# A change to a kernel

A Trainium2 kernel in Tile for eight cores. Each change is traced through the code before it is run; then its result is given, and at the end why.

## The inputs

From the reference program:

~~~python
kernel_name = 'mk_adj_preln_d2_adj_r2_d45499'
_drawn_inputs = setup_float32
def setup_float32(seed: int=0):
    np.random.seed(seed)
    _w = jnp.asarray
    def _rec_inputs():
        import jax
        import jax.numpy as jnp
        _gk = jax.random.key(0)
        x = -8.776e-05 + 1 * jax.random.normal(jax.random.fold_in(_gk, 1), (10000, 128), jnp.float32)
        _a = jax.random.bernoulli(jax.random.fold_in(_gk, 2), 0.0016, (10000, 10000))
        _a = jnp.logical_or(_a, jnp.eye(10000, dtype=bool))
        _af = _a.astype(jnp.float32)
        _af = _af * jax.random.uniform(jax.random.fold_in(_gk, 3), (10000, 10000), jnp.float32, 0.05, 1)
        adj = _af
        return (x, adj)
    x, adj = _rec_inputs()
    def _L0_gnn_setup():
        import jax, jax.numpy as jnp
        import numpy as np
        N_USER = 10000
        N_ITEM = 10000
        HID = 128
        key = jax.random.key(0)
        k1, k2, k3, k4, k5, k6, k7 = jax.random.split(key, 7)
        scale = 1.0 / np.sqrt(HID)
        return {'user_feat': jax.random.normal(k1, (N_USER, HID), dtype=jnp.float32), 'item_feat': jax.random.normal(k2, (N_ITEM, HID), dtype=jnp.float32), 'adj': jax.random.uniform(k3, (N_USER, N_ITEM), dtype=jnp.float32), 'W_item': jax.random.uniform(k4, (HID, HID), dtype=jnp.float32, minval=-scale, maxval=scale), 'b_item': jax.random.uniform(k5, (HID,), dtype=jnp.float32, minval=-scale, maxval=scale), 'W_user': jax.random.uniform(k6, (HID, HID), dtype=jnp.float32, minval=-scale, maxval=scale), 'b_user': jax.random.uniform(k7, (HID,), dtype=jnp.float32, minval=-scale, maxval=scale)}
    _L0_gnn_all = _L0_gnn_setup()
    _L0_gnn_in = {k: v for k, v in _L0_gnn_all.items() if k in ('item_feat', 'W_item', 'b_item', 'W_user', 'b_user')}
    del _L0_gnn_all
    def _L1_gnn_setup():
        import jax, jax.numpy as jnp
        import numpy as np
        key = jax.random.key(0)
        k1, k2, k3, k4 = jax.random.split(key, 4)
        N, F_in, F_out = (4096, 128, 128)
        x = jax.random.normal(k1, (N, F_in), dtype=jnp.float32)
        adj = jax.random.uniform(k2, (N, N), dtype=jnp.float32)
        lim = 1.0 / np.sqrt(F_in)
        W = jax.random.uniform(k3, (F_out, F_in), dtype=jnp.float32, minval=-lim, maxval=lim)
        b = jax.random.uniform(k4, (F_out,), dtype=jnp.float32, minval=-lim, maxval=lim)
        return {'x': x, 'adj': adj, 'W': W, 'b': b}
    _L1_gnn_all = _L1_gnn_setup()
    _L1_gnn_in = {k: v for k, v in _L1_gnn_all.items() if k in ('W', 'b')}
    del _L1_gnn_all
    return {'x': x, 'adj': adj, 'L0_gnn_item_feat': _L0_gnn_in['item_feat'], 'L0_gnn_W_item': _L0_gnn_in['W_item'], 'L0_gnn_b_item': _L0_gnn_in['b_item'], 'L0_gnn_W_user': _L0_gnn_in['W_user'], 'L0_gnn_b_user': _L0_gnn_in['b_user'], 'L1_gnn_W': _L1_gnn_in['W'], 'L1_gnn_b': _L1_gnn_in['b']}
def setup_float32(seed=0):
    import zlib
    import numpy as np
    out = dict(_drawn_inputs(seed))
    spreads = {}
    factors = {}
    for name, (base, spread) in spreads.items():
        noise = np.random.default_rng([zlib.crc32(name.encode()), seed]).standard_normal(out[name].shape)
        drawn = base * np.exp(spread * noise) if base else spread * noise
        out[name] = jnp.asarray(drawn.astype(out[name].dtype))
    for name, factor in factors.items():
        out[name] = (out[name] * factor).astype(out[name].dtype)
    return out
def setup_inputs():
    return {k: jnp.asarray(v).astype(jnp.bfloat16) for k, v in setup_float32(0).items()}
~~~

## The kernel

This version passes the check below.

~~~python
from concourse import mybir
BF16 = mybir.dt.bfloat16
F32 = mybir.dt.float32
U32 = mybir.dt.uint32
ACT = mybir.ActivationFunctionType
ALU = mybir.AluOpType
N = 10000
F = 128
RP = 1250
G = 10
BASE = [128 * g for g in range(9)] + [RP - 128]
EPS = 1e-5
GROUPS = [list(range(8))]
def input_shard_spec():
    rows = ("core_a", "core_b", "hbm")
    return {"x": (rows, None), "adj": (rows, None)}
def kernel(tc, ins, outs):
    nc = tc.nc
    x, adj, item = ins["x"], ins["adj"], ins["L0_gnn_item_feat"]
    out = outs[0]
    from concourse.masks import make_identity
    n_res = 6
    order = list(range(G))
    res = order[G - n_res:]
    dropped = order[: G - n_res]
    mine = [nc.dram_tensor(f"mine{g}", [16, 8 * F], BF16) for g in range(G)]
    chunks = [res, dropped]
    with (
        tc.sbuf_pool(name="const", bufs=1) as cp,
        tc.sbuf_pool(name="adjp", bufs=n_res) as ap_,
        tc.sbuf_pool(name="stage", bufs=3) as sp,
        tc.sbuf_pool(name="work", bufs=2) as wp,
        tc.psum_pool(name="acc0", bufs=2) as pa0,
        tc.psum_pool(name="acc1", bufs=1) as pa1,
        tc.psum_pool(name="psm", bufs=1) as psm,
    ):
        ident = cp.tile([128, 128], BF16, name="ident")
        make_identity(nc, ident[:])
        wT = {}
        for wn in ("L0_gnn_W_item", "L0_gnn_W_user", "L1_gnn_W"):
            w = wp.tile([128, 128], BF16, name="wld")
            nc.scalar.dma_start(out=w[:], in_=ins[wn][:, :])
            pt = psm.tile([128, 128], BF16, name="ptr")
            nc.tensor.transpose(pt[:], w[:], ident[:])
            t = cp.tile([128, 128], BF16, name=f"T{wn}")
            nc.scalar.copy(t[:], pt[:])
            wT[wn] = t
        bias = {}
        for bn in ("L0_gnn_b_item", "L0_gnn_b_user", "L1_gnn_b"):
            t = cp.tile([128, F], BF16, name=f"B{bn}")
            nc.scalar.dma_start(out=t[:], in_=ins[bn].rearrange("(o f) -> o f", o=1)[:, :].to_broadcast([128, F]))
            bias[bn] = t
        epst = cp.tile([128, 1], F32, name="epst")
        nc.vector.memset(epst[:], EPS)
        zero = cp.tile([16, 8 * F], BF16, name="zero")
        nc.vector.memset(zero[:], 0.0)
        nc.scalar.dma_start(out=mine[9][:, :], in_=zero[:])
        itm = cp.tile([128, 80, F + 2], BF16, name="itm")
        nc.gpsimd.memset(itm[:, 72:80, :], 0.0)
        nc.gpsimd.memset(itm[:, :, F:F + 2], 1.0)
        iv = item.rearrange("(r o) f -> r o f", r=8)
        for g in range(G):
            k = 8 if g < 9 else 6
            st = wp.tile([128, 8, F], BF16, name="istage")
            nc.scalar.dma_start(
                out=st[:, 0:k, :],
                in_=iv[:, 128 * g:128 * g + 16 * k, :].rearrange("r (c k) f -> (r c) k f", k=k) if False else
                iv[:, 128 * g:128 * g + 16 * k, :].rearrange("r (c k) f -> r c (k f)", k=k),
            )
            nc.scalar.copy(itm[:, 8 * g:8 * g + k, 0:F], st[:, 0:k, :])
        for r in range(8):
            nc.scalar.dma_start(out=itm[16 * r + 15:16 * r + 16, 78:80, 0:F],
                                in_=iv[r:r + 1, 1248:1250, :])
        sup = cp.tile([128, 80, F], BF16, name="sup")
        xt = cp.tile([128, G, F], BF16, name="xt")
        for g in range(G):
            nc.scalar.dma_start(out=xt[:, g, :], in_=x[BASE[g]:BASE[g] + 128, :])
        hx = cp.tile([128, G, F], F32, name="hx")
        dis = cp.tile([128, G], F32, name="dis")
        def layernorm_relu(src, dst):
            st = wp.tile([128, 6], F32, name="bst")
            nc.vector.bn_stats(st[:], src)
            mv = wp.tile([128, 2], F32, name="bmv")
            nc.vector.bn_aggr(mv[:], st[:])
            sd = wp.tile([128, 1], F32, name="bsd")
            nc.scalar.activation(sd[:], mv[:, 1:2], ACT.Sqrt, bias=epst[:])
            rs = wp.tile([128, 1], F32, name="brs")
            nc.vector.reciprocal(rs[:], sd[:])
            nm = wp.tile([128, 1], F32, name="bnm")
            nc.vector.scalar_tensor_tensor(nm[:], mv[:, 0:1], -1.0, rs[:], ALU.mult, ALU.mult)
            nc.scalar.activation(dst, src, ACT.Relu, bias=nm[:], scale=rs[:])
        def transposed(src):
            pt = psm.tile([128, 128], BF16, name="ptr")
            nc.tensor.transpose(pt[:], src, ident[:])
            t = wp.tile([128, 128], BF16, name="trs")
            nc.scalar.copy(t[:], pt[:])
            return t
        for g in range(G):
            hr = wp.tile([128, F], BF16, name="hr")
            layernorm_relu(xt[:, g, :], hr[:])
            hT = transposed(hr[:])
            py = psm.tile([128, F], F32, name="py")
            nc.tensor.matmul(py[:], hT[:], wT["L0_gnn_W_user"][:], start=True, stop=True)
            nc.vector.tensor_tensor(hx[:, g, :], py[:], bias["L0_gnn_b_user"][:], ALU.add)
        def load_group(g):
            a = ap_.tile([128, 40, 128], U32, name="adjT")
            av = adj[BASE[g]:BASE[g] + 128, :].rearrange("(b r) (q c) -> b q r c", b=4, q=4)
            for b in range(4):
                s = sp.tile([128, 2500], BF16, name="stg")
                for q in range(4):
                    nc.sync.dma_start(out=s[32 * q:32 * q + 32, :], in_=av[b, q])
                s32 = s[:].bitcast(U32).rearrange("p (s u) -> p s u", s=2)
                nc.vector.transpose(
                    a[:, 0:36, 32 * b:32 * b + 32],
                    s32[:, :, 0:576].rearrange("p s (g c t) -> p g t s c", g=9, c=16, t=4))
                nc.vector.transpose(
                    a[:, 36:39, 32 * b:32 * b + 32],
                    s32[:, :, 576:624].rearrange("p s (c t) -> p t s c", t=3))
                nc.vector.transpose(
                    a[:, 39, 32 * b:32 * b + 32],
                    s32[:, :, 579:625:3])
            return a[:].bitcast(BF16).rearrange("p k (m e) -> p k m e", e=2)
        acc1 = [pa1.tile([128, 4, F], F32, name=f"accb{i}") for i in range(3)]
        adjT = {}
        with tc.collective(replica_groups=GROUPS, shared_outs=[sup[:]], sems=G) as cc:
            for g in order:
                aT = load_group(g)
                if g in res:
                    adjT[g] = aT
                acc = pa0.tile([128, F + 1], F32, name="acc")
                for k in range(80):
                    nc.tensor.matmul(acc[:], aT[:, k // 2, :, k % 2], itm[:, k, 0:F + 1],
                                     start=(k == 0), stop=(k == 79))
                ag = wp.tile([128, F], BF16, name="ag")
                nc.scalar.copy(ag[:], acc[:, 0:F])
                rsum = wp.tile([128, 1], F32, name="rsum")
                nc.vector.tensor_copy(rsum[:], acc[:, F:F + 1])
                deg = wp.tile([128, 1], F32, name="deg")
                nc.vector.tensor_scalar(deg[:], rsum[:], 1.0, None, ALU.add)
                isz = wp.tile([128, 1], F32, name="isz")
                nc.vector.tensor_scalar(isz[:], deg[:], 0.0, None, ALU.is_equal)
                dsf = wp.tile([128, 1], F32, name="dsf")
                nc.vector.tensor_tensor(dsf[:], deg[:], isz[:], ALU.add)
                dsq = wp.tile([128, 1], F32, name="dsq")
                nc.scalar.activation(dsq[:], dsf[:], ACT.Sqrt)
                drc = wp.tile([128, 1], F32, name="drc")
                nc.vector.reciprocal(drc[:], dsq[:])
                dneg = wp.tile([128, 1], F32, name="dneg")
                nc.vector.scalar_tensor_tensor(dneg[:], isz[:], -1.0, drc[:], ALU.mult, ALU.mult)
                nc.vector.tensor_tensor(dis[:, g:g + 1], drc[:], dneg[:], ALU.add)
                agT = transposed(ag[:])
                py = psm.tile([128, F], F32, name="py")
                nc.tensor.matmul(py[:], agT[:], wT["L0_gnn_W_item"][:], start=True, stop=True)
                pre = wp.tile([128, F], F32, name="pre")
                nc.vector.scalar_tensor_tensor(pre[:], bias["L0_gnn_b_item"][:], rsum[:], hx[:, g, :],
                                               ALU.mult, ALU.add)
                y = wp.tile([128, F], F32, name="y")
                nc.vector.tensor_tensor(y[:], py[:], pre[:], ALU.add)
                x1 = wp.tile([128, F], F32, name="x1")
                nc.vector.scalar_tensor_tensor(x1[:], y[:], 0.0, xt[:, g, :], ALU.max, ALU.add)
                hr = wp.tile([128, F], BF16, name="hr")
                layernorm_relu(x1[:], hr[:])
                hT = transposed(hr[:])
                ps = psm.tile([128, F], F32, name="py")
                nc.tensor.matmul(ps[:], hT[:], wT["L1_gnn_W"][:], start=True, stop=True)
                sb = wp.tile([128, F], F32, name="sb")
                nc.vector.tensor_tensor(sb[:], ps[:], bias["L1_gnn_b"][:], ALU.add)
                sd = wp.tile([128, F], BF16, name="sd")
                nc.vector.tensor_scalar(sd[:], sb[:], dis[:, g:g + 1], None, ALU.mult)
                nc.vector.scalar_tensor_tensor(hx[:, g, :], sd[:], dis[:, g:g + 1], x1[:], ALU.mult, ALU.add)
                if g < 9:
                    nc.scalar.dma_start(out=mine[g][:, :].rearrange("c (k f) -> (c k) f", k=8), in_=sd[:])
                else:
                    nc.scalar.dma_start(out=mine[g][:, 0:6 * F].rearrange("c (k f) -> c k f", k=6), in_=sd[30:126, :])
                    nc.scalar.dma_start(out=mine[g][15, 6 * F:8 * F].rearrange("(k f) -> k f", k=2), in_=sd[126:128, :])
                dst = sup[:, 8 * g:8 * g + 8, :].rearrange("p k f -> p (k f)")
                inc = cc.remote_dma_broadcast_einops(dst, mine[g][:, :], remote_sem=cc.sems[g],
                                                     repeat="R c f -> S (R c) f")
                cc.wait_inc(cc.sems[g], inc, acquire=[dst])
        slot = {g: (acc1[i // 4], i % 4) for i, g in enumerate(res + dropped)}
        opened = set()
        def l1(g, aT, cols):
            bank, j = slot[g]
            for c in cols:
                for k in range(8 * c, 8 * c + 8):
                    first = id(bank) not in opened
                    opened.add(id(bank))
                    nc.tensor.matmul(bank[:, j, :], aT[:, k // 2, :, k % 2], sup[:, k, :],
                                     start=first, stop=(k == 79), skip_group_check=True)
        for c in range(G):
            for g in res:
                l1(g, adjT[g], [c])
        fin = {}
        def finish(g):
            bank, j = slot[g]
            fo = wp.tile([128, F], BF16, name="fo")
            nc.vector.scalar_tensor_tensor(fo[:], bank[:, j, :], dis[:, g:g + 1], hx[:, g, :], ALU.mult, ALU.add)
            lo = 30 if g == 9 else 0
            n = 128 - lo
            a = off[g]
            nc.sync.dma_start(out=mo[cid[g]][a:a + n, :], in_=fo[lo:128, :])
        off, cid, mo, go = {}, {}, {}, {}
        for i, ch in enumerate(chunks):
            a = 0
            for g in ch:
                off[g], cid[g] = a, i
                a += 98 if g == 9 else 128
            mo[i] = nc.dram_tensor(f"mo{i}", [a, F], BF16)
            go[i] = nc.dram_tensor(f"go{i}", [8, a, F], BF16)
        ov = out.rearrange("(r n) f -> r n f", r=8)
        def ship(i):
            n = mo[i].shape[0]
            with tc.collective(replica_groups=GROUPS, shared_outs=[go[i][:, :, :]], sems=1) as cc:
                inc = cc.remote_dma_broadcast_einops(
                    go[i].flatten() if False else go[i][:, :, :].rearrange("r n f -> (r n f)"),
                    mo[i][:, :].rearrange("n f -> (n f)"),
                    remote_sem=cc.sems[0], repeat="R c -> S (R c)")
                cc.wait_inc(cc.sems[0], inc, acquire=[go[i][:, :, :]])
            g0 = chunks[i][0]
            b0 = 128 * g0
            nc.sync.dma_start(out=ov[:, b0:b0 + n, :], in_=go[i][:, :, :])
        for g in res:
            finish(g)
        ship(0)
        for g in dropped:
            aT = load_group(g)
            l1(g, aT, range(G))
        for g in dropped:
            finish(g)
        ship(1)
~~~

## The check

Each version is built for the chip and then run in the instruction-level simulator with its race detector on. The run must end, and the outputs must be finite and agree with the reference within bounds. A version can fail by a data race, a semaphore race, a deadlock, NaN or inf, wrong values, a read of memory that it has not written, or a refusal by the build. The simulator fills memory that was never written with NaN and refuses most reads of bytes that still belong to an earlier tile. Tile gives a tile its slot at its first write; tiles of one tag take their slots in the order in which the code first writes them, while other ready work may be reordered; a deadlock over slots is found when the kernel is built.

## Change 1, to the kernel above

~~~diff
--- before.py
+++ after.py
@@ -1,230 +1,292 @@
+import contextlib
 from concourse import mybir
+from concourse.masks import make_identity
 BF16 = mybir.dt.bfloat16
 F32 = mybir.dt.float32
 U32 = mybir.dt.uint32
 ACT = mybir.ActivationFunctionType
 ALU = mybir.AluOpType
-N = 10000
 F = 128
 RP = 1250
 G = 10
-BASE = [128 * g for g in range(9)] + [RP - 128]
+NROW = [128] * 9 + [98]
+NK = [8] * 9 + [7]
 EPS = 1e-5
 GROUPS = [list(range(8))]
+BANKS = [[0, 1, 2, 3], [4, 5, 6, 7], [8, 9]]
+SHIPS = [[0, 1], [2, 3], [4, 5], [6, 7], [8], [9]]
+CHUNKS = [(0, 1), (2, 3), (4,), (5, 6), (7, 8), (9,)]
+N_BIG = 23
+N_SMALL = 14
 def input_shard_spec():
     rows = ("core_a", "core_b", "hbm")
     return {"x": (rows, None), "adj": (rows, None)}
 def kernel(tc, ins, outs):
     nc = tc.nc
     x, adj, item = ins["x"], ins["adj"], ins["L0_gnn_item_feat"]
-    out = outs[0]
-    from concourse.masks import make_identity
-    n_res = 6
-    order = list(range(G))
-    res = order[G - n_res:]
-    dropped = order[: G - n_res]
-    mine = [nc.dram_tensor(f"mine{g}", [16, 8 * F], BF16) for g in range(G)]
-    chunks = [res, dropped]
+    ov = outs[0].rearrange("(r n) f -> r n f", r=8)
+    mine = [nc.dram_tensor(f"mine{g}", [16, NK[g] * F], BF16) for g in range(G)]
+    nout = [sum(NROW[g] for g in b) for b in SHIPS]
+    mo = [nc.dram_tensor(f"mo{i}", [n, F], BF16) for i, n in enumerate(nout)]
+    go = [nc.dram_tensor(f"go{i}", [8, n, F], BF16) for i, n in enumerate(nout)]
     with (
         tc.sbuf_pool(name="const", bufs=1) as cp,
-        tc.sbuf_pool(name="adjp", bufs=n_res) as ap_,
+        tc.sbuf_pool(name="adjb", bufs=N_BIG) as apb,
+        tc.sbuf_pool(name="adjs", bufs=N_SMALL) as aps,
         tc.sbuf_pool(name="stage", bufs=3) as sp,
         tc.sbuf_pool(name="work", bufs=2) as wp,
         tc.psum_pool(name="acc0", bufs=2) as pa0,
         tc.psum_pool(name="acc1", bufs=1) as pa1,
         tc.psum_pool(name="psm", bufs=1) as psm,
     ):
-        ident = cp.tile([128, 128], BF16, name="ident")
-        make_identity(nc, ident[:])
-        wT = {}
-        for wn in ("L0_gnn_W_item", "L0_gnn_W_user", "L1_gnn_W"):
-            w = wp.tile([128, 128], BF16, name="wld")
-            nc.scalar.dma_start(out=w[:], in_=ins[wn][:, :])
-            pt = psm.tile([128, 128], BF16, name="ptr")
-            nc.tensor.transpose(pt[:], w[:], ident[:])
-            t = cp.tile([128, 128], BF16, name=f"T{wn}")
-            nc.scalar.copy(t[:], pt[:])
-            wT[wn] = t
-        bias = {}
-        for bn in ("L0_gnn_b_item", "L0_gnn_b_user", "L1_gnn_b"):
-            t = cp.tile([128, F], BF16, name=f"B{bn}")
-            nc.scalar.dma_start(out=t[:], in_=ins[bn].rearrange("(o f) -> o f", o=1)[:, :].to_broadcast([128, F]))
-            bias[bn] = t
-        epst = cp.tile([128, 1], F32, name="epst")
-        nc.vector.memset(epst[:], EPS)
-        zero = cp.tile([16, 8 * F], BF16, name="zero")
-        nc.vector.memset(zero[:], 0.0)
-        nc.scalar.dma_start(out=mine[9][:, :], in_=zero[:])
-        itm = cp.tile([128, 80, F + 2], BF16, name="itm")
-        nc.gpsimd.memset(itm[:, 72:80, :], 0.0)
-        nc.gpsimd.memset(itm[:, :, F:F + 2], 1.0)
-        iv = item.rearrange("(r o) f -> r o f", r=8)
-        for g in range(G):
-            k = 8 if g < 9 else 6
-            st = wp.tile([128, 8, F], BF16, name="istage")
-            nc.scalar.dma_start(
-                out=st[:, 0:k, :],
-                in_=iv[:, 128 * g:128 * g + 16 * k, :].rearrange("r (c k) f -> (r c) k f", k=k) if False else
-                iv[:, 128 * g:128 * g + 16 * k, :].rearrange("r (c k) f -> r c (k f)", k=k),
-            )
-            nc.scalar.copy(itm[:, 8 * g:8 * g + k, 0:F], st[:, 0:k, :])
-        for r in range(8):
-            nc.scalar.dma_start(out=itm[16 * r + 15:16 * r + 16, 78:80, 0:F],
-                                in_=iv[r:r + 1, 1248:1250, :])
-        sup = cp.tile([128, 80, F], BF16, name="sup")
-        xt = cp.tile([128, G, F], BF16, name="xt")
-        for g in range(G):
-            nc.scalar.dma_start(out=xt[:, g, :], in_=x[BASE[g]:BASE[g] + 128, :])
-        hx = cp.tile([128, G, F], F32, name="hx")
-        dis = cp.tile([128, G], F32, name="dis")
-        def layernorm_relu(src, dst):
-            st = wp.tile([128, 6], F32, name="bst")
-            nc.vector.bn_stats(st[:], src)
-            mv = wp.tile([128, 2], F32, name="bmv")
-            nc.vector.bn_aggr(mv[:], st[:])
-            sd = wp.tile([128, 1], F32, name="bsd")
-            nc.scalar.activation(sd[:], mv[:, 1:2], ACT.Sqrt, bias=epst[:])
-            rs = wp.tile([128, 1], F32, name="brs")
-            nc.vector.reciprocal(rs[:], sd[:])
-            nm = wp.tile([128, 1], F32, name="bnm")
-            nc.vector.scalar_tensor_tensor(nm[:], mv[:, 0:1], -1.0, rs[:], ALU.mult, ALU.mult)
-            nc.scalar.activation(dst, src, ACT.Relu, bias=nm[:], scale=rs[:])
-        def transposed(src):
-            pt = psm.tile([128, 128], BF16, name="ptr")
-            nc.tensor.transpose(pt[:], src, ident[:])
-            t = wp.tile([128, 128], BF16, name="trs")
-            nc.scalar.copy(t[:], pt[:])
-            return t
-        for g in range(G):
-            hr = wp.tile([128, F], BF16, name="hr")
-            layernorm_relu(xt[:, g, :], hr[:])
-            hT = transposed(hr[:])
-            py = psm.tile([128, F], F32, name="py")
-            nc.tensor.matmul(py[:], hT[:], wT["L0_gnn_W_user"][:], start=True, stop=True)
-            nc.vector.tensor_tensor(hx[:, g, :], py[:], bias["L0_gnn_b_user"][:], ALU.add)
-        def load_group(g):
-            a = ap_.tile([128, 40, 128], U32, name="adjT")
-            av = adj[BASE[g]:BASE[g] + 128, :].rearrange("(b r) (q c) -> b q r c", b=4, q=4)
-            for b in range(4):
-                s = sp.tile([128, 2500], BF16, name="stg")
-                for q in range(4):
-                    nc.sync.dma_start(out=s[32 * q:32 * q + 32, :], in_=av[b, q])
-                s32 = s[:].bitcast(U32).rearrange("p (s u) -> p s u", s=2)
-                nc.vector.transpose(
-                    a[:, 0:36, 32 * b:32 * b + 32],
-                    s32[:, :, 0:576].rearrange("p s (g c t) -> p g t s c", g=9, c=16, t=4))
-                nc.vector.transpose(
-                    a[:, 36:39, 32 * b:32 * b + 32],
-                    s32[:, :, 576:624].rearrange("p s (c t) -> p t s c", t=3))
-                nc.vector.transpose(
-                    a[:, 39, 32 * b:32 * b + 32],
-                    s32[:, :, 579:625:3])
-            return a[:].bitcast(BF16).rearrange("p k (m e) -> p k m e", e=2)
-        acc1 = [pa1.tile([128, 4, F], F32, name=f"accb{i}") for i in range(3)]
-        adjT = {}
-        with tc.collective(replica_groups=GROUPS, shared_outs=[sup[:]], sems=G) as cc:
-            for g in order:
-                aT = load_group(g)
-                if g in res:
-                    adjT[g] = aT
+        sup = cp.tile([128, 79, F], BF16, name="sup")
+        itm = cp.tile([128, 79, F + 2], BF16, name="itm")
+        with contextlib.ExitStack() as es:
+            es.enter_context(tc.manual_schedule())
+            def load(g, h):
+                t = sp.tile([128, 2, 2500], BF16, name="stg")
+                base = 128 * g + 64 * h
+                n = min(64, RP - base)
+                if n == 64:
+                    av = adj[base:base + 64, :].rearrange("(b r) (q c) -> q r b c", b=2, q=4)
+                    for q in range(4):
+                        nc.sync.dma_start(out=t[32 * q:32 * q + 32, :, :], in_=av[q])
+                else:
+                    nc.gpsimd.memset(t[:, 1, :].bitcast(U32), 0)
+                    av = adj[base:base + 32, :].rearrange("r (q c) -> q r c", q=4)
+                    aw = adj[base + 32:base + n, :].rearrange("r (q c) -> q r c", q=4)
+                    for q in range(4):
+                        nc.sync.dma_start(out=t[32 * q:32 * q + n - 32, 1, :], in_=aw[q])
+                    for q in range(4):
+                        nc.sync.dma_start(out=t[32 * q:32 * q + 32, 0, :], in_=av[q])
+                return t
+            def new_tiles():
+                return [(apb if len(c) > 1 else aps).tile([128, 4 * len(c), 128], U32,
+                                                          name="adjB" if len(c) > 1 else "adjS") for c in CHUNKS]
+            def flip(t, tiles, j, b):
+                m = 32 * b
+                c = CHUNKS[j]
+                off = 64 * c[0]
+                u = t[:, b % 2, :].bitcast(U32).rearrange("p (s u) -> p s u", s=2)
+                if j < 5:
+                    nc.vector.transpose(
+                        tiles[j][:, :, m:m + 32],
+                        u[:, :, off:off + 64 * len(c)].rearrange("p s (g c t) -> p g t s c", g=len(c), c=16, t=4))
+                else:
+                    nc.vector.transpose(
+                        tiles[5][:, 0:3, m:m + 32],
+                        u[:, :, off:off + 48].rearrange("p s (c t) -> p t s c", t=3))
+                    nc.vector.transpose(
+                        tiles[5][:, 3, :].bitcast(BF16)[:, m:m + 32],
+                        t[:, b % 2, :].rearrange("p (s v) -> p s v", s=2)[:, :, 1234:1250])
+            def lhs(tiles, k):
+                if k == 78:
+                    return tiles[5][:, 3, :].bitcast(BF16)[:, 0:128]
+                c, i = k // 8, k % 8
+                j = next(j for j, cc_ in enumerate(CHUNKS) if c in cc_)
+                b = 4 * (c - CHUNKS[j][0]) + i // 2
+                return tiles[j][:, b, :].bitcast(BF16).rearrange("p (m e) -> p m e", e=2)[:, :, i % 2]
+            def slots(cols):
+                return [k for c in cols for k in range(8 * c, 8 * c + NK[c])]
+            adjT = {}
+            st0 = [load(0, 0), load(0, 1)]
+            iv = item.rearrange("(r o) f -> r o f", r=8)
+            def load_item(g):
+                k = 8 if g < 9 else 6
+                nc.gpsimd.dma_start(
+                    out=sup[:, 8 * g:8 * g + k, :],
+                    in_=iv[:, 128 * g:128 * g + 16 * k, :].rearrange("r (c k) f -> r c (k f)", k=k))
+            xt = cp.tile([128, G, F], BF16, name="xt")
+            for g in range(4):
+                load_item(g)
+            ident = cp.tile([128, 128], BF16, name="ident")
+            make_identity(nc, ident[:])
+            nc.scalar.dma_start(out=xt[:, 0:9, :], in_=x[0:1152, :].rearrange("(g p) f -> p g f", p=128))
+            nc.gpsimd.memset(xt[:, 9, :], 0.0)
+            nc.scalar.dma_start(out=xt[0:98, 9, :], in_=x[1152:1250, :])
+            for g in range(4, G):
+                load_item(g)
+            nc.gpsimd.dma_start(out=sup[:, 78, :], in_=iv[:, 1234:1250, :])
+            wld = {}
+            for wn in ("L0_gnn_W_item", "L0_gnn_W_user", "L1_gnn_W"):
+                wld[wn] = cp.tile([128, 128], BF16, name=f"ld{wn}")
+                nc.gpsimd.dma_start(out=wld[wn][:], in_=ins[wn][:, :])
+            bias = {}
+            for bn in ("L0_gnn_b_item", "L0_gnn_b_user", "L1_gnn_b"):
+                t = cp.tile([128, F], BF16, name=f"B{bn}")
+                nc.gpsimd.dma_start(out=t[:], in_=ins[bn].rearrange("(o f) -> o f", o=1)[:, :].to_broadcast([128, F]))
+                bias[bn] = t
+            ones = cp.tile([128, 128], BF16, name="ones")
+            nc.gpsimd.memset(ones[:], 1.0 / 128)
+            zero = cp.tile([128, 512], BF16, name="zero")
+            nc.gpsimd.memset(zero[:], 0.0)
+            epst = cp.tile([128, 1], F32, name="epst")
+            nc.gpsimd.memset(epst[:], EPS)
+            nc.gpsimd.dma_start(out=mine[9][:, :], in_=zero[0:112, 0:128])
+            nc.vector.memset(itm[:, 0:78, F:F + 2], 1.0)
+            tiles = new_tiles()
+            adjT[0] = tiles
+            def copy_item(g):
+                k = 8 if g < 9 else 6
+                nc.vector.tensor_copy(itm[:, 8 * g:8 * g + k, 0:F], sup[:, 8 * g:8 * g + k, :])
+            def flips(bs, js):
+                for b in bs:
+                    for j in js:
+                        flip(st0[b // 2], tiles, j, b)
+            flips((0,), range(6))
+            copy_item(0)
+            flips((1,), range(6))
+            copy_item(1)
+            mv0 = cp.tile([128, G, 2], F32, name="mv0")
+            for g in range(G):
+                st = wp.tile([128, 6], F32, name="bst")
+                nc.vector.bn_stats(st[:], xt[:, g, :])
+                nc.vector.bn_aggr(mv0[:, g, :], st[:])
+            rs0 = cp.tile([128, G], F32, name="rs0")
+            nm0 = cp.tile([128, G], F32, name="nm0")
+            nc.scalar.activation(rs0[:], mv0[:, :, 1], ACT.Sqrt, bias=epst[:])
+            flips((2,), range(6))
+            nc.vector.reciprocal(rs0[:], rs0[:])
+            nc.vector.scalar_tensor_tensor(nm0[:], mv0[:, :, 0], -1.0, rs0[:], ALU.mult, ALU.mult)
+            for j in range(6):
+                flips((3,), (j,))
+                if j < 3:
+                    copy_item(2 + j)
+            for g in range(5, G):
+                copy_item(g)
+            valid = cp.tile([128, 1], F32, name="valid")
+            nc.vector.tensor_reduce(valid[:], ident[:].rearrange("p (a b) -> p a b", b=16)[:, :, 14:16],
+                                    mybir.AxisListType.XY, ALU.add)
+            nc.vector.tensor_scalar(itm[:, 78, 0:F], sup[:, 78, :], valid[:], None, ALU.mult)
+            nc.vector.tensor_copy(itm[:, 78, F:F + 1], valid[:])
+            def transposed(src, dst):
+                pt = psm.tile([128, 128], BF16, name="ptr")
+                nc.tensor.transpose(pt[:], src, ident[:])
+                nc.scalar.copy(dst, pt[:])
+            acc1 = [pa1.tile([128, len(b), F], F32, name=f"accb{i}") for i, b in enumerate(BANKS)]
+            slot = {g: (acc1[i], j) for i, b in enumerate(BANKS) for j, g in enumerate(b)}
+            for i, b in enumerate(BANKS):
+                nc.tensor.matmul(acc1[i][:].rearrange("p j f -> p (j f)"), zero[:, 0:128], zero[:, 0:128 * len(b)],
+                                 start=True, stop=True, skip_group_check=True)
+            wT = {}
+            for wn in wld:
+                wT[wn] = cp.tile([128, 128], BF16, name=f"T{wn}")
+                transposed(wld[wn][:], wT[wn][:])
+            def layer0_mm(g, acc, cols):
+                for k in slots(cols):
+                    nc.tensor.matmul(acc[:], lhs(adjT[g], k), itm[:, k, 0:F + 1], start=(k == 0), stop=(k == 78))
+            done = set()
+            def layer1(r, c):
+                bank, j = slot[r]
+                done.add((r, c))
+                for k in slots([c]):
+                    nc.tensor.matmul(bank[:, j, :], lhs(adjT[r], k), sup[:, k, :],
+                                     start=False, stop=(k == 78), skip_group_check=True)
+            hTu = cp.tile([128, G, F], BF16, name="hTu")
+            xs = cp.tile([128, G, F], F32, name="xs")
+            dis = cp.tile([128, G], F32, name="dis")
+            def pre(g):
+                hr = wp.tile([128, F], BF16, name="hr")
+                nc.scalar.activation(hr[:], xt[:, g, :], ACT.Relu, bias=nm0[:, g:g + 1], scale=rs0[:, g:g + 1])
+                transposed(hr[:], hTu[:, g, :])
+            def take(seq, n):
+                for _ in range(min(n, len(seq))):
+                    f, a = seq.pop(0)
+                    f(*a)
+            cc = es.enter_context(tc.collective(
+                replica_groups=GROUPS, shared_outs=[sup[:]] + [t[:, :, :] for t in go], sems=G + len(SHIPS)))
+            for g in range(G):
+                fl = []
                 acc = pa0.tile([128, F + 1], F32, name="acc")
-                for k in range(80):
-                    nc.tensor.matmul(acc[:], aT[:, k // 2, :, k % 2], itm[:, k, 0:F + 1],
-                                     start=(k == 0), stop=(k == 79))
+                if g == 0:
+                    layer0_mm(0, acc, (0, 1, 2, 3, 4))
+                    pre(0)
+                    layer0_mm(0, acc, (5, 6, 7, 8, 9))
+                else:
+                    layer0_mm(g, acc, range(G))
+                if g + 1 < G:
+                    s0, s1 = load(g + 1, 0), load(g + 1, 1)
+                    adjT[g + 1] = nt = new_tiles()
+                    fl = [(flip, (s0, nt, j, b)) for j in (0, 1, 3) for b in (0, 1)]
+                    fl += [(flip, (s0, nt, j, b)) for j in (4, 2, 5) for b in (0, 1)]
+                    fl += [(flip, (s1, nt, j, b)) for b in (2, 3) for j in range(6)]
+                todo = [(layer1, (r, c)) for c in reversed(range(G)) for r in range(G)
+                        if (r, c) not in done and max(r, c + 2) <= g]
+                rsum = wp.tile([128, 1], F32, name="rsum")
+                nc.scalar.copy(rsum[:], acc[:, F:F + 1])
                 ag = wp.tile([128, F], BF16, name="ag")
                 nc.scalar.copy(ag[:], acc[:, 0:F])
-                rsum = wp.tile([128, 1], F32, name="rsum")
-                nc.vector.tensor_copy(rsum[:], acc[:, F:F + 1])
-                deg = wp.tile([128, 1], F32, name="deg")
-                nc.vector.tensor_scalar(deg[:], rsum[:], 1.0, None, ALU.add)
+                dg = wp.tile([128, 128], BF16, name="dg")
+                nc.gpsimd.tensor_scalar(dg[:], ident[:], rsum[:], None, ALU.mult)
+                sq = wp.tile([128, 1], F32, name="sq")
                 isz = wp.tile([128, 1], F32, name="isz")
-                nc.vector.tensor_scalar(isz[:], deg[:], 0.0, None, ALU.is_equal)
-                dsf = wp.tile([128, 1], F32, name="dsf")
-                nc.vector.tensor_tensor(dsf[:], deg[:], isz[:], ALU.add)
-                dsq = wp.tile([128, 1], F32, name="dsq")
-                nc.scalar.activation(dsq[:], dsf[:], ACT.Sqrt)
-                drc = wp.tile([128, 1], F32, name="drc")
-                nc.vector.reciprocal(drc[:], dsq[:])
-                dneg = wp.tile([128, 1], F32, name="dneg")
-                nc.vector.scalar_tensor_tensor(dneg[:], isz[:], -1.0, drc[:], ALU.mult, ALU.mult)
-                nc.vector.tensor_tensor(dis[:, g:g + 1], drc[:], dneg[:], ALU.add)
-                agT = transposed(ag[:])
+                nc.gpsimd.tensor_scalar(isz[:], rsum[:], -1.0, None, ALU.is_equal)
+                nc.gpsimd.tensor_scalar(sq[:], rsum[:], isz[:], 1.0, ALU.add, ALU.add)
+                take(todo, 1)
+                agT = wp.tile([128, 128], BF16, name="agT")
+                transposed(ag[:], agT[:])
+                rt = wp.tile([128, 2], F32, name="rt")
+                nc.scalar.activation(rt[:, 0:1], sq[:], ACT.Sqrt)
+                take(todo, 1)
                 py = psm.tile([128, F], F32, name="py")
-                nc.tensor.matmul(py[:], agT[:], wT["L0_gnn_W_item"][:], start=True, stop=True)
-                pre = wp.tile([128, F], F32, name="pre")
-                nc.vector.scalar_tensor_tensor(pre[:], bias["L0_gnn_b_item"][:], rsum[:], hx[:, g, :],
-                                               ALU.mult, ALU.add)
-                y = wp.tile([128, F], F32, name="y")
-                nc.vector.tensor_tensor(y[:], py[:], pre[:], ALU.add)
-                x1 = wp.tile([128, F], F32, name="x1")
-                nc.vector.scalar_tensor_tensor(x1[:], y[:], 0.0, xt[:, g, :], ALU.max, ALU.add)
+                nc.tensor.matmul(py[:], hTu[:, g, :], wT["L0_gnn_W_user"][:], start=True, stop=False)
+                nc.tensor.matmul(py[:], ones[:], bias["L0_gnn_b_user"][:], start=False, stop=False)
+                nc.tensor.matmul(py[:], dg[:], bias["L0_gnn_b_item"][:], start=False, stop=False)
+                nc.tensor.matmul(py[:], agT[:], wT["L0_gnn_W_item"][:], start=False, stop=True)
+                take(fl, 9 if g < 4 else 6)
+                x1 = xs[:, g, :]
+                nc.vector.scalar_tensor_tensor(x1, py[:], 0.0, xt[:, g, :], ALU.max, ALU.add)
+                st = wp.tile([128, 6], F32, name="bst")
+                nc.vector.bn_stats(st[:], x1)
+                mv = wp.tile([128, 2], F32, name="bmv")
+                nc.vector.bn_aggr(mv[:], st[:])
+                nc.scalar.activation(rt[:, 1:2], mv[:, 1:2], ACT.Sqrt, bias=epst[:])
+                take(fl, 0)
+                ri = wp.tile([128, 2], F32, name="ri")
+                nc.vector.reciprocal(ri[:], rt[:])
+                nm = wp.tile([128, 1], F32, name="nm")
+                nc.vector.scalar_tensor_tensor(nm[:], mv[:, 0:1], -1.0, ri[:, 1:2], ALU.mult, ALU.mult)
+                nc.vector.scalar_tensor_tensor(dis[:, g:g + 1], isz[:], 0.0, ri[:, 0:1], ALU.is_equal, ALU.mult)
                 hr = wp.tile([128, F], BF16, name="hr")
-                layernorm_relu(x1[:], hr[:])
-                hT = transposed(hr[:])
-                ps = psm.tile([128, F], F32, name="py")
-                nc.tensor.matmul(ps[:], hT[:], wT["L1_gnn_W"][:], start=True, stop=True)
-                sb = wp.tile([128, F], F32, name="sb")
-                nc.vector.tensor_tensor(sb[:], ps[:], bias["L1_gnn_b"][:], ALU.add)
+                nc.scalar.activation(hr[:], x1, ACT.Relu, bias=nm[:], scale=ri[:, 1:2])
+                take(todo, 4)
+                hT = wp.tile([128, 128], BF16, name="hT")
+                transposed(hr[:], hT[:])
+                take(todo, 1)
+                ps = psm.tile([128, F], F32, name="ps")
+                nc.tensor.matmul(ps[:], ones[:], bias["L1_gnn_b"][:], start=True, stop=False)
+                nc.tensor.matmul(ps[:], hT[:], wT["L1_gnn_W"][:], start=False, stop=True)
                 sd = wp.tile([128, F], BF16, name="sd")
-                nc.vector.tensor_scalar(sd[:], sb[:], dis[:, g:g + 1], None, ALU.mult)
-                nc.vector.scalar_tensor_tensor(hx[:, g, :], sd[:], dis[:, g:g + 1], x1[:], ALU.mult, ALU.add)
+                nc.scalar.activation(sd[:], ps[:], ACT.Copy, scale=dis[:, g:g + 1])
                 if g < 9:
                     nc.scalar.dma_start(out=mine[g][:, :].rearrange("c (k f) -> (c k) f", k=8), in_=sd[:])
                 else:
-                    nc.scalar.dma_start(out=mine[g][:, 0:6 * F].rearrange("c (k f) -> c k f", k=6), in_=sd[30:126, :])
-                    nc.scalar.dma_start(out=mine[g][15, 6 * F:8 * F].rearrange("(k f) -> k f", k=2), in_=sd[126:128, :])
-                dst = sup[:, 8 * g:8 * g + 8, :].rearrange("p k f -> p (k f)")
+                    nc.scalar.dma_start(out=mine[g][:, 0:6 * F].rearrange("c (k f) -> c k f", k=6), in_=sd[0:96, :])
+                    nc.scalar.dma_start(out=mine[g][14:16, 6 * F:7 * F], in_=sd[96:98, :])
+                if g + 1 < G:
+                    pre(g + 1)
+                dst = sup[:, 8 * g:8 * g + NK[g], :].rearrange("p k f -> p (k f)")
                 inc = cc.remote_dma_broadcast_einops(dst, mine[g][:, :], remote_sem=cc.sems[g],
                                                      repeat="R c f -> S (R c) f")
                 cc.wait_inc(cc.sems[g], inc, acquire=[dst])
-        slot = {g: (acc1[i // 4], i % 4) for i, g in enumerate(res + dropped)}
-        opened = set()
-        def l1(g, aT, cols):
-            bank, j = slot[g]
-            for c in cols:
-                for k in range(8 * c, 8 * c + 8):
-                    first = id(bank) not in opened
-                    opened.add(id(bank))
-                    nc.tensor.matmul(bank[:, j, :], aT[:, k // 2, :, k % 2], sup[:, k, :],
-                                     start=first, stop=(k == 79), skip_group_check=True)
-        for c in range(G):
-            for g in res:
-                l1(g, adjT[g], [c])
-        fin = {}
-        def finish(g):
-            bank, j = slot[g]
-            fo = wp.tile([128, F], BF16, name="fo")
-            nc.vector.scalar_tensor_tensor(fo[:], bank[:, j, :], dis[:, g:g + 1], hx[:, g, :], ALU.mult, ALU.add)
-            lo = 30 if g == 9 else 0
-            n = 128 - lo
-            a = off[g]
-            nc.sync.dma_start(out=mo[cid[g]][a:a + n, :], in_=fo[lo:128, :])
-        off, cid, mo, go = {}, {}, {}, {}
-        for i, ch in enumerate(chunks):
-            a = 0
-            for g in ch:
-                off[g], cid[g] = a, i
-                a += 98 if g == 9 else 128
-            mo[i] = nc.dram_tensor(f"mo{i}", [a, F], BF16)
-            go[i] = nc.dram_tensor(f"go{i}", [8, a, F], BF16)
-        ov = out.rearrange("(r n) f -> r n f", r=8)
-        def ship(i):
-            n = mo[i].shape[0]
-            with tc.collective(replica_groups=GROUPS, shared_outs=[go[i][:, :, :]], sems=1) as cc:
+                take(fl, 6)
+                nc.vector.scalar_tensor_tensor(xs[:, g, :], sd[:], dis[:, g:g + 1], x1, ALU.mult, ALU.add)
+                take(fl, 99)
+                take(todo, 99)
+            for i, b in enumerate(SHIPS):
+                fo = wp.tile([128, 2, F], BF16, name="fo")
+                for j, r in enumerate(b):
+                    for c in range(G):
+                        if (r, c) not in done:
+                            layer1(r, c)
+                    bank, jj = slot[r]
+                    nc.vector.scalar_tensor_tensor(fo[:, j, :], bank[:, jj, :], dis[:, r:r + 1], xs[:, r, :],
+                                                   ALU.mult, ALU.add)
+                n = NROW[b[0]]
+                nc.scalar.dma_start(out=mo[i][:, :].rearrange("(j p) f -> p j f", p=n), in_=fo[0:n, 0:len(b), :])
                 inc = cc.remote_dma_broadcast_einops(
-                    go[i].flatten() if False else go[i][:, :, :].rearrange("r n f -> (r n f)"),
-                    mo[i][:, :].rearrange("n f -> (n f)"),
-                    remote_sem=cc.sems[0], repeat="R c -> S (R c)")
-                cc.wait_inc(cc.sems[0], inc, acquire=[go[i][:, :, :]])
-            g0 = chunks[i][0]
-            b0 = 128 * g0
-            nc.sync.dma_start(out=ov[:, b0:b0 + n, :], in_=go[i][:, :, :])
-        for g in res:
-            finish(g)
-        ship(0)
-        for g in dropped:
-            aT = load_group(g)
-            l1(g, aT, range(G))
-        for g in dropped:
-            finish(g)
-        ship(1)
+                    go[i][:, :, :].rearrange("r n f -> (r n f)"), mo[i][:, :].rearrange("n f -> (n f)"),
+                    remote_sem=cc.sems[G + i], repeat="R c -> S (R c)")
+                cc.wait_inc(cc.sems[G + i], inc, acquire=[go[i][:, :, :]])
+                b0 = 128 * b[0]
+                nc.sync.dma_start(out=ov[:, b0:b0 + nout[i], :], in_=go[i][:, :, :])
~~~

### Trace

1. The diff, in order.
   - Constants: `NROW`, `NK`, `BANKS`, `SHIPS`, `CHUNKS`; 79 slots replace 80.
   - `mine[9]` becomes [16, 896]. `mo`/`go` become six pairs.
   - Pool `adjp` splits into `adjb` (23 × [128,8,128] U32) and `adjs` (14 × [128,4,128]); `stg` becomes [128,2,2500].
   - `tc.manual_schedule()` is entered. `load`, `flip`, `lhs` and `slots` replace `load_group`.
   - Item rows are staged in `sup` and copied to `itm`; slot 78 is masked by `valid`.
   - Zero matmuls open the `accb*` banks. Biases go through PE (`ones`, `dg`).
   - One collective with 16 semaphores covers `sup` and all `go`; layer 1 is interleaved through `todo`.
   - The tail runs over `SHIPS`.

2. SBUF space, in bytes per partition, rounded to 32.
   - Adjacency: 23·4096 + 14·2048 = 122880. Stage: 3·10016 = 30048.
   - Const: sup 20224, itm 20544, xt 2560, ident 256, three `ld` 768, biases 768, ones 256, zero 1024, epst 32, mv0 96, rs0 and nm0 128, valid 32, three `T` 768, hTu 2560, xs 5120, dis 64; sum 55200.
   - Work: eight small tags 256, six of 256 bytes 1536, fo 512; 2304·2 = 4608.
   - Total 212736. The Trainium skill's SBUF page gives 224 − 16, about 208 KiB, so at most some 256 bytes remain. It fits, unless the builder keeps something unseen.
   - PSUM: acc 2, accb 3, and ptr, py, ps 3: eight banks.

3. Do the slots for the adjacency tiles deadlock? Each group takes four big and two small. `max(r, c + 2) <= g` sets the last reader: chunk (0,1) is finished at step max(r,3), (2,3) at max(r,5), (5,6) at max(r,8), (7,8) in the tail.
   - Live big tiles at the start of steps 3 to 8: 16, 16, 19, 16, 18, 20. Adding four gives 20, 20, 23, 20, 22, 24.
   - Step 8 exceeds 23 by one. Its `todo` begins with c = 6, r = 0, 1, and two `take(todo, 1)` precede `take(fl, 9 if g < 4 else 6)`. Two (5,6) tiles are therefore released before any flip, and the first six flips open only j = 0, 1, 3.
   - Small tiles: step 5 reaches 12 + 2 = 14. Step 6 starts at 14, but its first seven todos are column 4, and all seven are traced before the flips of j = 2 and 5.
   
   This count relies on slots being taken from a free pool, as Tile's allocator does. Every release then precedes the need in program order, so no cycle forms.

4. Stage tiles: `st0` is wholly flipped before step 0 loads group 1. Each later pair ends in `take(fl, 99)`. Two of three slots suffice.

5. Is the adjacency layout kept? For chunk (7,8), off = 448 and 128 words per s are read, up to 576. Output partition 32q+16s+c is 16·core + c, and block (g,t) holds columns 128g+8c+2t+e, which matches `(c k)` of the item rows. Chunk 9 reads words 576 to 623, columns 1152 to 1247, as slots 72 to 77.
   - Slot 78 transposes bf16 columns 1234 to 1249 onto 16·core + v. Only v = 14, 15 are new. `valid` sums ident over `14:16` of each 16, so it is 1 exactly there, and `itm[:, 78, 0:F]` and the ones column are masked by it.
   - `itm[:, 78, F+1]` stays unwritten, but the matmul reads `0:F + 1`, which stops short of it.
   - In layer 1, `mine[9]` is zeroed and `mine[9][14:16, 6 * F:7 * F]` takes sd[96:98], rows 1248 and 1249. Duplicated columns meet zeros.

6. Last group: load(9,1) has base 1216, n = 34. `memset` fills t[:,1], then two rows per q are loaded, and block 2 goes to t[:,0]. xt[:,9] is zeroed before its 98 rows. Rows 98 to 127 are finite, and the ship uses `fo[0:n]` with n = 98.

7. Can a peer's broadcast overwrite `sup` while item rows are still being copied? The loads and copies are traced before `tc.collective(... shared_outs=[sup[:]] + ...)`, and a collective's ready signals are what peers wait for. The code for those signals is not shown. The visible order puts every item read ahead of the entry, so the signal can depend on them. Layer 1 then reads column c only from step c+2, after `cc.wait_inc(cc.sems[g], inc, acquire=[dst])`; columns 8 and 9 are read in the tail, also after theirs.

8. Semaphores: sems[0..9] for groups and sems[G+i], i = 0..5, for ships; 16 requested, each used once. No two waits share one.

9. PSUM accumulation. The PSUM page says `first_mm` clears the bits of a whole bank per quadrant. Each `accb` is opened by one full-width zero matmul with start=True, and all layer-1 matmuls use start=False, so interleaved regions add. `accb2` is opened over 256 columns, all it has. In the tail DVE reads slot j while PE next writes j+1 of the same bank; Tile serializes a same-bank pair of engines within a tensor.

10. Arithmetic. `py` sums user, b_user (128 · 1/128), rsum·b_item via the diagonal `dg`, and the item product. `dg` rounds rsum to bf16, a relative error near 0.002, which is small. isz = (rsum == −1), sq = rsum+isz+1, and dis = (isz == 0)/sqrt(sq), as before. `sd` is (ps)·dis from ACT, and xs in place becomes sd·dis + x1 after `hr` has read x1. `pre(g + 1)` fills hTu before step g+1 uses it.

11. Operands. GpSimd reads only SBUF (`rsum` is copied out of PSUM by ACT). Each DVE instruction has at most one PSUM input. `valid` reduces into F32, so no low-precision sum arises. The zeroing DMA moves 112·128 = 14336 = 16·896 elements; differing shapes of equal size already occur in the passing item load. That zero write and the later `sd` writes to `mine[9]` overlap in a tracked DRAM tensor, so Tile orders them.

12. Tail: SHIPS rows 256, 256, 256, 256, 128, 98 sum to 1250, and b0 = 128·b[0] places each. `done` covers all (r, c) before each bank is read.

13. No fault was followed to a failure. The riskiest new access is the remote write into `sup` over the staged item rows, closed by entering the collective after the copies. The thin space margin and the slot count at step 8 come next; the latter is closed by the two early `take(todo, 1)`. The forecast is a pass.

Verdict before the run: it passes the check (chance of passing: 82 in 100).

### Result

The version passed the check.

## Why change 1 passed

A near version deadlocked:

~~~text
concourse.bass_interp.DeadlockException: Deadlock detected!
Tile adjS_1181 (needed by I-1299, InstStreamTranspose from kernel.py::78) is waiting for a slot of tag 'adjS' (without tag= or offset=, a tile's tag is its name) of pool 'adjs' (bufs=11); all of that tag's slots are held by adjS_1178, adjS_181, adjS_184, adjS_426, adjS_429, adjS_598, adjS_601, adjS_770, adjS_773, adjS_966, adjS_969.
Tile stg_1638 (needed by I-1639, InstDMACopy from kernel.py::55) is waiting for a slot of tag 'stg' (without tag= or offset=, a tile's tag is its name) of pool 'stage' (bufs=3); all of that tag's slots are held by stg_1171, stg_1394, stg_1399.
[cut]
~~~

From that version to this one (the hunks that bear on the fault; 14 others are left out):

~~~diff
--- before.py
+++ after.py
@@ -16,7 +17,6 @@
 SHIPS = [[0, 1], [2, 3], [4, 5], [6, 7], [8], [9]]
 CHUNKS = [(0, 1), (2, 3), (4,), (5, 6), (7, 8), (9,)]
-HALF = 320
-N_BIG = 24
-N_SMALL = 11
+N_BIG = 23
+N_SMALL = 14
 def input_shard_spec():
     rows = ("core_a", "core_b", "hbm")
@@ -214,7 +208,8 @@
                     s0, s1 = load(g + 1, 0), load(g + 1, 1)
                     adjT[g + 1] = nt = new_tiles()
-                    fl = [(flip, (s0, nt, j, b)) for b in range(4) for j in range(3)]
-                    fl += [(flip, (s1, nt, j, b)) for b in range(4) for j in range(3, 6)]
-                todo = [(layer1, (r, c)) for c in range(G) for r in range(G)
+                    fl = [(flip, (s0, nt, j, b)) for j in (0, 1, 3) for b in (0, 1)]
+                    fl += [(flip, (s0, nt, j, b)) for j in (4, 2, 5) for b in (0, 1)]
+                    fl += [(flip, (s1, nt, j, b)) for b in (2, 3) for j in range(6)]
+                todo = [(layer1, (r, c)) for c in reversed(range(G)) for r in range(G)
                         if (r, c) not in done and max(r, c + 2) <= g]
                 rsum = wp.tile([128, 1], F32, name="rsum")
@@ -239,13 +234,13 @@
                 nc.tensor.matmul(py[:], dg[:], bias["L0_gnn_b_item"][:], start=False, stop=False)
                 nc.tensor.matmul(py[:], agT[:], wT["L0_gnn_W_item"][:], start=False, stop=True)
-                take(fl, 7)
-                x1 = wp.tile([128, F], F32, name="x1")
-                nc.vector.scalar_tensor_tensor(x1[:], py[:], 0.0, xt[:, g, :], ALU.max, ALU.add)
+                take(fl, 9 if g < 4 else 6)
+                x1 = xs[:, g, :]
+                nc.vector.scalar_tensor_tensor(x1, py[:], 0.0, xt[:, g, :], ALU.max, ALU.add)
                 st = wp.tile([128, 6], F32, name="bst")
-                nc.vector.bn_stats(st[:], x1[:])
+                nc.vector.bn_stats(st[:], x1)
                 mv = wp.tile([128, 2], F32, name="bmv")
                 nc.vector.bn_aggr(mv[:], st[:])
                 nc.scalar.activation(rt[:, 1:2], mv[:, 1:2], ACT.Sqrt, bias=epst[:])
-                take(fl, 2)
+                take(fl, 0)
                 ri = wp.tile([128, 2], F32, name="ri")
                 nc.vector.reciprocal(ri[:], rt[:])
~~~

The tightest place is the small adjacency pool. Each group takes two `adjS` tiles, chunks (4,) and (9,). Layer 0 reads both in the group's own step. Layer 1 then reads chunk 9 only in the tail, and column 4 first at step 6, because `todo` admits (r, c) only where `max(r, c + 2) <= g`. Group 6 is loaded during step 5, so seven groups, 14 tiles, are live before any release. `N_SMALL = 14` covers that exactly.

At step 6, `reversed(range(G))` puts column 4 first. The takes of 1, 1, 4 and 1 run its seven entries before the flips reach j = 2 and 5, since the early flips open only j = 0, 1, 3.

The near version had 11. The message shows ten tiles held, likely those of groups 0 to 4, plus adjS_1178; adjS_1181, likely group 5's chunk (9,), needed a twelfth. Step 5's layer-0 matmuls need that tile, and the releases are traced in step 6, behind those matmuls on PE, whose written order `tc.manual_schedule()` keeps, so the cycle closes. stg_1638 waits as a consequence, since unfinished flips hold staging slots.

The rule is Tile's: a tile's release depends on all its accessors, so its slot returns only after the last reader. The message itself shows only which tiles still hold the slots. Whether 14 slots with the old orders would build was not run.

On a chip. No chip run of this version is shown, and a pass in the simulator leaves that open.

The trace in hindsight. Step 3 decided it: its small-tile counts, 12 + 2 = 14 at step 5 and seven column-4 todos before the j = 2 and 5 flips at step 6, recount correctly, as do the big totals 20, 20, 23, 20, 22, 24 and step 2's 212736 bytes.

Step 13 ranked the remote write into `sup` first and named only the step 8 big-tile count among the slots, though the small pool had no spare slot and is where the near version failed.

Step 7 rested on unprinted ready-signal code, and step 3's closing on allocator behaviour; the pass settles both for this schedule, the first in the simulator, the second, along with the space margin, at the build.

To carry over. When a change keeps tiles resident across steps and defers their readers, count per pool tag the tiles live at each step, including the group being prefetched, and compare the largest count with `bufs`. Then, where `tc.manual_schedule()` fixes the order of each engine, check that the releasing readers are traced before the writes that need their slots.
